# A change to a kernel

A Trainium2 kernel in raw Bass. Each change is traced through the code before it is run; then its result is given, and at the end why.

## The inputs

From the reference program:

~~~python
kernel_name = 'mk_adj_resnorm_d4_adj_r2_64a9f6'
~~~

The reference program's inputs, by name, type and shape:

~~~text
x: float32 [64, 128, 128]
adj: int32 [64, 128, 128]
nodemask: float32 [64, 128]
L0_gnn_W_fwd: float32 [128, 128]
L0_gnn_W_bwd: float32 [128, 128]
L0_gnn_W_loop: float32 [128, 128]
L0_gnn_Wg_fwd: float32 [128, 128]
L0_gnn_Wg_bwd: float32 [128, 128]
L0_gnn_Wg_loop: float32 [128, 128]
L0_gnn_b_fwd: float32 [39, 128]
L0_gnn_b_bwd: float32 [39, 128]
L0_gnn_b_loop: float32 [1, 128]
L0_gnn_bg_fwd: float32 [39, 128]
L0_gnn_bg_bwd: float32 [39, 128]
L0_gnn_bg_loop: float32 [1, 128]
L1_gnn_W: float32 [128, 128]
L1_gnn_a_1: float32 [128, 1]
L1_gnn_a_2: float32 [128, 1]
L1_gnn_a_12: float32 [128, 128]
L1_gnn_W_1: float32 [128, 128]
L1_gnn_W_2: float32 [128, 128]
L2_gnn_Wq: float32 [128, 128]
L2_gnn_bq: float32 [128]
L2_gnn_Wk: float32 [128, 128]
L2_gnn_bk: float32 [128]
L2_gnn_Wv: float32 [128, 128]
L2_gnn_bv: float32 [128]
L2_gnn_Wo: float32 [128, 128]
L2_gnn_bo: float32 [128]
L3_gnn_W: float32 [128, 128]
L3_gnn_a: float32 [32]
~~~

## The kernel

This version passes the check below. Parts that the changes do not touch are left out, as marked.

~~~python
from contextlib import ExitStack
import concourse.bass as bass
from concourse import mybir
F32 = mybir.dt.float32
BF16 = mybir.dt.bfloat16
I32 = mybir.dt.int32
ALU = mybir.AluOpType
ACT = mybir.ActivationFunctionType
AX = mybir.AxisListType
GRAPHS, N, D = 64, 128, 128
G = 4
BATCHES = GRAPHS // G
W = G * D
HEADS = 8
HD = D // HEADS
HP = 32
HQ = 4
UNITS = G * HEADS // HQ
ALPHA = 0.2
EPS = 1e-5
MASKED = -1e30
REL_LAST = 40
RELS = REL_LAST - 1
def need(eng, sem, value):
    if not isinstance(value, int) or value > 0:
        eng.wait_ge(sem, value)
def need_or(eng, sem, value, before, count):
    if isinstance(value, int) and value <= 0:
        eng.wait_ge(before, count)
    else:
        eng.wait_ge(sem, value)
def real(b):
    return not isinstance(b, int) or 0 <= b < BATCHES
def every_batch(eng, body, before=False, after=0):
    for b in range(-1 if before else 0, 4):
        body(b, b % 2, b // 2)
    with eng.Fori(2, BATCHES // 2 - 1) as turn:
        body(2 * turn, 0, turn)
        body(2 * turn + 1, 1, turn)
    for b in range(BATCHES - 2, BATCHES + after):
        body(b, b % 2, b // 2)
def build(nc, t, out, layers=4):
    ctx = ExitStack()
    with ctx:
        def sb(name, shape, dt=F32):
            return ctx.enter_context(nc.sbuf_tensor(name, shape, dt))
        sems = {}
        def sem(name):
            if name not in sems:
                sems[name] = ctx.enter_context(nc.semaphore(name))
            return sems[name]
        bank = [ctx.enter_context(nc.psum_tensor(f"bank{i}", [128, 512], F32)) for i in range(8)]
        def cols(i, n=D):
            return slice(i * n, i * n + n)
        identf = sb("identf", [128, 128])
        identb = sb("identb", [128, 128], BF16)
# ... lines 57 to 60 left out
        NAT = ["L0_gnn_W_loop", "L0_gnn_Wg_loop", "L1_gnn_W", "L1_gnn_a_12", "L2_gnn_Wq", "L2_gnn_Wk",
# ... lines 62 to 64 left out
        nat = {n: nat_all[:, cols(i)] for i, n in enumerate(NAT)}
# ... lines 66 to 83 left out
        wo_pad = sb("wo_pad", [128, HEADS * HP])
        woT_pad = sb("woT_pad", [128, 2 * D])
        a3_prod = sb("a3_prod", [128, 2 * D])
        a3_sum = sb("a3_sum", [128, 2 * HEADS])
        a3_w = sb("a3_w", [128, 128])
        X = sb("X", [128, GRAPHS * D])
        mask1 = sb("mask1", [128, GRAPHS * N], BF16)
        mask2 = sb("mask2", [128, GRAPHS * N], BF16)
# ... lines 92 to 97 left out
        xT = [sb(f"xT{s}", [128, W]) for s in range(2)]
# ... lines 99 to 119 left out
        vx = [sb(f"vx{s}", [128, G * HEADS * HP]) for s in range(2)]
        P = [sb(f"P{i}", [128, HQ * N]) for i in range(4)]
# ... lines 122 to 126 left out
        rd3 = [sb(f"rd3{i}", [128, HEADS]) for i in range(2)]
        oT = [sb(f"oT{i}", [128, 2 * N]) for i in range(2)]
        eT = [sb(f"eT{s}", [128, W], BF16) for s in range(2)]
        er = sb("er", [128, W])
        block = ctx.enter_context(nc.Block())
        def v3(ap, a):
            return ap.rearrange("p (a c) -> p a c", a=a)
        def over(ap, shape):
            return ap.broadcast_to(shape)
        def x_of(b):
            return X[:, bass.ts(b, W)]
        def heads_of(mask, b, g):
            return mask[:, bass.ts(G * b + g, N)].unsqueeze(1).broadcast_to([128, HQ, N])
        prep = []
        def add(dst, lhsT, rhs=None, after=-1):
            prep.append((dst, lhsT, rhs, after))
            return len(prep) - 1
# ... lines 144 to 166 left out
        STEPS = GRAPHS * (RELS + 1)
        def if_general(eng, body):
            eng.wait_ge(sem("flag_set"), 1)
            value = eng.value_load(flag[0:1, 0:1], min_val=0, max_val=1)
            with eng.If(value > 0):
                eng.wait_ge(sem("L0_norm_done"), BATCHES)
                body(eng)
                eng.wait_ge(sem("G_kept"), 16 * GRAPHS)
        def general_steps(eng, step, bias=None):
            step(0, 0, True, 0)
            with eng.Fori(1, GRAPHS) as g:
                step(g, g, True, 0)
            with eng.Fori(0, RELS) as r:
                if bias:
                    bias(r)
                with eng.Fori(0, GRAPHS) as g:
                    step(GRAPHS * (r + 1) + g, g, False, r)
        def general_sync(sp):
            def body(sp):
                def bias(r):
                    sp.wait_ge(sem("G_hg"), GRAPHS * (r + 1))
                    for i, n in enumerate(("b_fwd", "bg_fwd", "b_bwd", "bg_bwd")):
                        src = t[f"L0_gnn_{n}"][bass.ds(r, 1), :].rearrange("a d -> (a d)").partition_broadcast(128)
                        sp.dma_start(gbias[:, cols(i)], src).then_inc(sem("G_bias"), 16)
                def load(i, g, loop, r):
                    need(sp, sem("G_sum"), i)
                    sp.dma_start(gx, t["x"][bass.ds(g, 1)].rearrange("g n d -> (g n) d")).then_inc(sem("G_x"), 16)
                    sp.dma_start(ga, t["adj"][bass.ds(g, 1)].rearrange("g n d -> (g n) d")).then_inc(sem("G_adj"), 16)
                general_steps(sp, load, bias)
                def again(g):
                    sp.wait_ge(sem("G_sum"), STEPS)
                    need(sp, sem("G_y"), g)
                    sp.dma_start(gx, t["x"][bass.ds(g, 1)].rearrange("g n d -> (g n) d")).then_inc(sem("G_x"), 16)
                    sp.wait_ge(sem("G_norm"), g + 1)
                    sp.dma_start(X[:, bass.ts(g, D)], xn[0][:, 0:D]).then_inc(sem("G_kept"), 16)
# ... lines 202 to 218 left out
                def bias(r):
                    dve.wait_ge(sem("G_onehot"), GRAPHS * (r + 1))
                    dve.wait_ge(sem("G_bias"), 64 * (r + 1))
                    nc.vector.tensor_scalar(rel[:], rel[:], 1.0, None, ALU.add).then_inc(sem("G_rel"), 1)
# ... lines 223 to 265 left out
        def general_act(act):
            def body(act):
                def step(i, g, loop, r):
                    act.wait_ge(sem("G_hg"), i + 1)
                    gate = v3(ghg, 4)[:, 1:(2 if loop else 4):2, :]
                    nc.scalar.activation(gate, gate, ACT.Sigmoid).then_inc(sem("G_gate"), 1)
                general_steps(act, step)
            if_general(act, body)
# ... lines 274 to 298 left out
            def body(pool):
                def norm(g):
                    need(pool, sem("G_kept"), 16 * g)
                    pool.wait_ge(sem("G_stats"), g + 1)
                    nc.gpsimd.tensor_tensor(gln[:, 2:3], gln[:, 1:2], neghalf[:, 0:1], ALU.pow)
                    pool.drain()
                    nc.gpsimd.tensor_scalar(xn[0][:, 0:D], yb[0][:, 0:D], gln[:, 0:1], gln[:, 2:3], ALU.add, ALU.mult)\
                      .then_inc(sem("G_norm"), 1)
                norm(0)
                with pool.Fori(1, GRAPHS) as g:
                    norm(g)
            if_general(pool, body)
        @block.sync
        def _(sp):
            def load(b, s, turn):
                need(sp, sem("L0_y_done"), b - 1)
                need(sp, sem("L0_masks_done"), b - 1)
                sp.dma_start(v3(xs[s][:], G), t["x"][bass.ts(b, G)].rearrange("g n d -> n g d"))\
                  .then_inc(sem(f"x_loaded{s}"), 16)
                sp.dma_start(v3(adj[s][:], G), t["adj"][bass.ts(b, G)].rearrange("g n m -> n g m"))\
                  .then_inc(sem(f"adj_loaded{s}"), 16)
            def keep(L, b, s, turn):
                sp.wait_ge(sem(f"L{L}_norm_done"), b + 1)
                if L < layers - 1:
                    sp.dma_start(x_of(b), xn[s][:]).then_inc(sem(f"L{L}_kept{s}"), 16)
                else:
                    sp.dma_start(out[bass.ts(b, G)].rearrange("g n d -> n g d"), v3(xn[s][:], G))\
                      .then_inc(sem(f"L{L}_kept{s}"), 16)
            def layer(L, load, lag):
                def both(b, s, turn):
                    if real(b):
                        load(b, s, turn)
                    if real(b - lag):
                        keep(L, b - lag, (s + lag) % 2, turn)
                every_batch(sp, both)
                for b in range(BATCHES, BATCHES + lag):
                    both(b, b % 2, b // 2)
            def stage(L):
                def load(b, s, turn):
                    if isinstance(b, int) and b < 2:
                        sp.wait_ge(sem("L0_y_done" if L == 1 else f"L{L - 1}_xT_mm"), BATCHES - 1 + b)
                        free = None
                    else:
                        free = sp.snap(b - 1)
                        sp.wait_ge(sem(f"L{L}_xT_mm"), free)
                    sp.wait_ge(sem(f"L{L - 1}_kept{s}"), 16 * (turn + 1))
                    sp.dma_start(xs[s][:], x_of(b)).then_inc(sem(f"L{L}_staged{s}"), 16)
                return load
            layer(0, load, 2)
            general_sync(sp)
            for L, lag in ((1, 4), (2, 4), (3, 4)):
                if L < layers:
                    layer(L, stage(L), lag)
            for s in range(2):
                sp.wait_ge(sem(f"L{layers - 1}_kept{s}"), 16 * BATCHES // 2)
        def norm_pool(pool, L, b, s, turn):
            if isinstance(b, int) and b < 2:
                if L > 0:
                    pool.wait_ge(sem(f"L{L - 1}_kept{s}"), 16 * BATCHES // 2)
            else:
                pool.wait_ge(sem(f"L{L}_kept{s}"), 16 * turn)
            pool.wait_ge(sem(f"L{L}_stats_done"), b + 1)
            nc.gpsimd.tensor_tensor(ln[s][:, 2 * G:3 * G], ln[s][:, G:2 * G], neghalf[:], ALU.pow)
            pool.drain()
            for g in range(G):
                last = nc.gpsimd.tensor_scalar(xn[s][:, cols(g)], yb[s][:, cols(g)], ln[s][:, g:g + 1],
                                               ln[s][:, 2 * G + g:2 * G + g + 1], ALU.add, ALU.mult)
            last.then_inc(sem(f"L{L}_norm_done"), 1)
        def y_slot_free(dve, L, b):
            if isinstance(b, int) and b < 2:
                if L > 0:
                    dve.wait_ge(sem(f"L{L - 1}_norm_done"), BATCHES - 1 + b)
            else:
                dve.wait_ge(sem(f"L{L}_norm_done"), b - 1)
        def stats_dve(dve, L, b, s):
            dve.wait_ge(sem(f"L{L}_y_done"), b + 1)
            for g in range(G):
                nc.vector.bn_stats(bn[s][:, cols(g, 6)], yb[s][:, cols(g)])
            dve.drain()
            for g in range(G):
                nc.vector.bn_aggr(mv[s][:, cols(g, 2)], bn[s][:, cols(g, 6)])
            dve.drain()
            m = v3(mv[s][:], G)
            nc.vector.tensor_scalar(ln[s][:, 0:G], m[:, :, 0], -1.0, None, ALU.mult)
            nc.vector.tensor_scalar(ln[s][:, G:2 * G], m[:, :, 1], EPS, None, ALU.add)\
              .then_inc(sem(f"L{L}_stats_done"), 1)
        @block.gpsimd
        def _(pool):
            nc.gpsimd.memset(identf[:], 0.0)
            nc.gpsimd.memset(sel1[:], 0.0)
            nc.gpsimd.memset(sel2[:], 0.0)
            nc.gpsimd.memset(headmask[:], 1.0)
            nc.gpsimd.memset(neghalf[:], -0.5).then_inc(sem("pool_set"), 1)
            steps = 1
            pool.wait_ge(sem("pool_set"), steps)
            def select(out_, pattern, base, op=ALU.not_equal, fill=1.0, step=1):
                nonlocal steps
                nc.gpsimd.affine_select(out=out_, in_=out_, compare_op=op, fill=fill, base=base,
                                        pattern=pattern, channel_multiplier=step).then_inc(sem("pool_set"), 1)
                steps += 1
                pool.wait_ge(sem("pool_set"), steps)
            select(identf[:], [[-1, 128]], 0)
            nc.gpsimd.tensor_copy(identb[:], identf[:]).then_inc(sem("ident"), 1)
            select(headmask[:], [[-HD, HEADS]], 0, ALU.is_ge, 0.0)
            select(headmask[:], [[HD, HEADS]], HD - 1, ALU.is_ge, 0.0, -1)
            for part in range(3):
                select(sel2[:].rearrange("p (h c) -> p h c", h=HEADS), [[-1, HEADS], [0, 128]], -32 * part)
                select(sel1[:].rearrange("p (h c) -> p h c", h=HEADS), [[-1, HEADS], [0, 128]], -32 * part - HEADS)
            nc.gpsimd.memset(er[:, 0:1], 0.0).then_inc(sem("pool_ready"), 1)
            def layer0(b, s, turn):
                pool.wait_ge(sem("L0_gate"), b + 1)
                need(pool, sem("L0_z_mm"), b - 1)
                hgv = v3(hg[s][:], 2 * G)
                nc.gpsimd.tensor_tensor(v3(vals[s][:], G), hgv[:, 0:2 * G:2, :], hgv[:, 1:2 * G:2, :], ALU.mult)\
                  .then_inc(sem("L0_vals"), 1)
                if real(b - 1):
                    norm_pool(pool, 0, b - 1, 1 - s, turn - 1 + s)
            every_batch(pool, layer0)
            norm_pool(pool, 0, BATCHES - 1, 1, BATCHES // 2 - 1)
            general_pool(pool)
            if layers > 1:
                every_batch(pool, lambda b, s, turn: norm_pool(pool, 1, b, s, turn))
            if layers > 2:
                def layer2(b, s, turn):
                    if real(b + 1):
                        pool.wait_ge(sem("L2_k"), b + 2)
                        need(pool, sem("L2_s_mm"), UNITS * b)
                        nc.gpsimd.tensor_tensor(kexp[:, cols((1 - s) * HEADS, W)], kT[:],
                                                headmask[:, 0:1].broadcast_to([128, W]), ALU.mult)
                        for h in range(1, HEADS):
                            last = nc.gpsimd.tensor_scalar(kexp[:, cols((1 - s) * HEADS + h, W)], kT[:],
                                                           headmask[:, h:h + 1], 1.0, ALU.mult, ALU.mult)
                        last.then_inc(sem("L2_kexp"), 1)
                    if real(b - 1):
                        norm_pool(pool, 2, b - 1, 1 - s, turn - 1 + s)
                every_batch(pool, layer2, before=True, after=1)
            if layers > 3:
                def layer3(b, s, turn):
                    for u in range(UNITS):
                        if real(b):
                            pool.wait_ge(sem("L3_max"), UNITS * b + u + 1)
                            nc.gpsimd.tensor_tensor(v3(P[u % 4][:], HQ), v3(P[u % 4][:], HQ),
                                                    nmx[u % 4][:].unsqueeze(2).broadcast_to([128, HQ, N]), ALU.add)\
                              .then_inc(sem("L3_less_max"), 1)
                        if u == 1 and real(b - 2):
                            norm_pool(pool, 3, b - 2, s, turn - 1)
                every_batch(pool, layer3, after=2)
        @block.scalar
        def _(act):
            def row(ap, n):
                return ap.rearrange("a n -> (a n)").partition_broadcast(128) if len(ap.shape) == 2 else ap.partition_broadcast(128)
            def col(ap):
                return ap.rearrange("n a -> n a") if len(ap.shape) == 2 else ap.unsqueeze(1)
# ... lines 452 to 458 left out
            for dst, src in loads:
                act.dma_start(dst, src).then_inc(sem("params"), 16)
            sems["n_params"] = 16 * len(loads)
            act.wait_ge(sem("params"), 16 * len(loads))
            nc.scalar.mul(qk_bias[:, 2:3], qk_bias[:, 0:1], HD ** -0.5).then_inc(sem("bq_scaled"), 1)
            def layer0(b, s, turn):
                act.wait_ge(sem("L0_xT_mm"), b + 1)
                need(act, sem("L0_hg_mm"), b - 1)
                nc.scalar.copy(xT[s][:], bank[0][:]).then_inc(sem("L0_xT"), 1)
                act.wait_ge(sem("L0_hg"), b + 1)
                g = v3(hg[s][:], 2 * G)[:, 1:2 * G:2, :]
                nc.scalar.activation(g, g, ACT.Sigmoid).then_inc(sem("L0_gate"), 1)
# ... lines 471 to 501 left out
            def copy_pT(L, b, u, lag):
                bb, uu = b + (u - lag) // UNITS, (u - lag) % UNITS
                if real(bb):
                    act.wait_ge(sem(f"L{L}_pT_mm"), UNITS * bb + uu + 1)
                    need(act, sem(f"L{L}_pv_mm"), UNITS * bb + uu - 1)
                    nc.scalar.copy(pT[uu % 2][:], bank[2 + uu % 2][:]).then_inc(sem(f"L{L}_pT"), 1)
            def copy_oT(L, b, u, lag):
                if (u - lag) % 2 == 0:
                    bb, g = b + (u - lag) // UNITS, (u - lag) % UNITS // 2
                    if real(bb):
                        act.wait_ge(sem(f"L{L}_pv_mm"), UNITS * bb + 2 * g + 2)
                        need(act, sem(f"L{L}_out_mm"), G * bb + g - 1)
                        nc.scalar.copy(oT[g % 2][:], bank[6][:, cols(g % 2, 2 * N)]).then_inc(sem(f"L{L}_oT"), 1)
            def layer2(b, s, turn):
                for u in range(UNITS):
                    if u == 6 and real(b + 1):
                        act.wait_ge(sem("L2_q_mm"), b + 2)
                        need(act, sem("L2_s_mm"), UNITS * b)
                        nc.scalar.activation(qT[1 - s], bank[4][:], ACT.Identity, bias=qk_bias[:, 2:3],
                                             scale=HD ** -0.5).then_inc(sem("L2_q"), 1)
                    copy_oT(2, b, u, 5)
                    if real(b):
                        U = UNITS * b + u
# ... lines 525 to 532 left out
                every_batch(act, layer2, before=True, after=1)
            def layer3(b, s, turn):
                for u in range(UNITS):
                    if u == 2 and real(b + 1):
                        act.wait_ge(sem("L3_xT_mm"), b + 2)
                        need(act, sem("L3_wh_mm"), b)
                        nc.scalar.copy(xT[1 - s][:], bank[4][:]).then_inc(sem("L3_xT"), 1)
                    if u == 7 and real(b + 1):
                        act.wait_ge(sem("L3_wh_mm"), b + 2)
                        need(act, sem("L3_pv_mm"), UNITS * b)
                        nc.scalar.copy(vx[1 - s][:].rearrange("p (g h c) -> p g h c", g=G, h=HEADS)[:, :, :, 0:HD],
                                       bank[4][:].rearrange("p (g h c) -> p g h c", g=G, h=HEADS)).then_inc(sem("L3_wh"), 1)
                    if real(b):
                        U = UNITS * b + u
                        act.wait_ge(sem("L3_s_mm"), U + 1)
                        need(act, sem("L3_leaky"), U - 1)
                        nc.scalar.mul(t3[u % 2][:], bank[u % 2][:], ALPHA).then_inc(sem("L3_scaled"), 1)
                    copy_oT(3, b, u, 6)
                    bb, uu = b + (u - 1) // UNITS, (u - 1) % UNITS
                    if real(bb):
                        act.wait_ge(sem("L3_less_max"), UNITS * bb + uu + 1)
                        nc.scalar.activation(P[uu % 4][:], P[uu % 4][:], ACT.Exp).then_inc(sem("L3_exp"), 1)
                    copy_pT(3, b, u, 3)
            if layers > 3:
                every_batch(act, layer3, before=True, after=1)
        @block.vector
        def _(dve):
            for s in range(2):
                nc.vector.memset(vx[s][:], 0.0)
            nc.vector.memset(wo_pad[:], 0.0)
            nc.vector.memset(a3_w[:], 0.0).then_inc(sem("dve_set"), 1)
            dve.wait_ge(sem("dve_set"), 1)
            for s in range(2):
                nc.vector.memset(vx[s][:].rearrange("p (a c) -> p a c", c=HP)[:, :, HD:HD + 1], 1.0)
# ... lines 567 to 569 left out
            for half in range(2):
                nc.vector.tensor_tensor(v3(a3_prod[:, cols(half)], HEADS), v3(nat["L3_gnn_W"], HEADS),
                                        a3_row[:, cols(half, HD)].unsqueeze(1).broadcast_to([128, HEADS, HD]), ALU.mult)\
                  .then_inc(sem("dve_set"), 1)
            dve.wait_ge(sem("dve_set"), 3)
            nc.vector.tensor_reduce(a3_sum[:], v3(a3_prod[:], 2 * HEADS), AX.X, ALU.add).then_inc(sem("dve_set"), 1)
            dve.wait_ge(sem("dve_set"), 4)
            for part in range(3):
                nc.vector.tensor_copy(a3_w[:, 32 * part:32 * part + HEADS], a3_sum[:, HEADS:2 * HEADS])
                nc.vector.tensor_copy(a3_w[:, 32 * part + HEADS:32 * part + 2 * HEADS], a3_sum[:, 0:HEADS])\
                  .then_inc(sem("dve_set"), 1)
            for i, (dst, *_) in enumerate(prep):
                dve.wait_ge(sem("prep_mm"), i + 1)
                nc.vector.tensor_copy(dst, bank[i % 4][:, 0:dst.shape[-1]]).then_inc(sem("prep"), 1)
            def l0_front(b, s, turn):
                dve.wait_ge(sem(f"adj_loaded{s}"), 16 * (turn + 1))
# ... lines 586 to 597 left out
            def l0_back(b, s):
                dve.wait_ge(sem("L0_z_mm"), b + 1)
                y_slot_free(dve, 0, b)
                nc.vector.scalar_tensor_tensor(yb[s][:], bank[3][:], 0.0, xs[s][:], ALU.max, ALU.add)\
                  .then_inc(sem("L0_y_done"), 1)
                stats_dve(dve, 0, b, s)
            def layer0(b, s, turn):
                l0_front(b, s, turn)
                if real(b - 1):
                    l0_back(b - 1, 1 - s)
# ... lines 608 to 610 left out
            def layer1(b, s, turn):
                if real(b):
                    dve.wait_ge(sem("L1_xT_mm"), b + 1)
                    need(dve, sem("L1_z_mm"), b - 1)
                    nc.vector.tensor_copy(xT[s][:], bank[0][:]).then_inc(sem("L1_xT"), 1)
                if real(b - 1):
                    dve.wait_ge(sem("L1_exp"), b)
# ... lines 618 to 639 left out
            def layer2(b, s, turn):
                for u in range(UNITS):
                    if real(b):
                        U = UNITS * b + u
# ... lines 644 to 647 left out
                    if u == 2 and real(b + 1):
                        dve.wait_ge(sem("L2_xT_mm"), b + 2)
                        need(dve, sem("L2_v_mm"), b)
                        nc.vector.tensor_copy(xT[1 - s][:], bank[4][:]).then_inc(sem("L2_xT"), 1)
                    if u == 4 and real(b + 1):
                        dve.wait_ge(sem("L2_k_mm"), b + 2)
# ... lines 654 to 664 left out
                    if real(bb):
                        U = UNITS * bb + uu
                        dve.wait_ge(sem("L2_exp"), U + 1)
                        nc.vector.reciprocal(rd[uu % 4][:], den[uu % 4][:]).then_inc(sem("L2_rden"), 1)
                        dve.wait_ge(sem("L2_rden"), U + 1)
                        nc.vector.tensor_tensor(v3(P[uu % 4][:], HQ), v3(P[uu % 4][:], HQ),
# ... lines 671 to 682 left out
                        stats_dve(dve, 2, b - 1, 1 - s)
            if layers > 2:
                every_batch(dve, layer2, before=True, after=1)
            def layer3(b, s, turn):
                for u in range(UNITS):
                    if real(b):
                        U = UNITS * b + u
                        dve.wait_ge(sem("L3_scaled"), U + 1)
                        need(dve, sem("L3_pT_mm"), U - 3)
                        nc.vector.tensor_tensor(P[u % 4][:], bank[u % 2][:], t3[u % 2][:], ALU.max)\
                          .then_inc(sem("L3_leaky"), 1)
                        dve.wait_ge(sem("L3_leaky"), U + 1)
                        need(dve, sem("L3_less_max"), U - 3)
                        nc.vector.tensor_reduce(nmx[u % 4][:], v3(P[u % 4][:], HQ), AX.X, ALU.max, negate=True)\
                          .then_inc(sem("L3_max"), 1)
                    if u == 4 and real(b + 1):
                        dve.wait_ge(sem("L3_e_mm"), b + 2)
                        need(dve, sem("L3_s_mm"), UNITS * b)
                        dst = eT[1 - s]
                        nc.vector.tensor_copy(dst[:], bank[5][:]).then_inc(sem("L3_part"), 1)
                        dve.wait_ge(sem("L3_part"), 4 * (b + 1) + 1)
                        nc.vector.tensor_tensor(er[:], bank[5][:], dst[:], ALU.subtract).then_inc(sem("L3_part"), 1)
                        dve.wait_ge(sem("L3_part"), 4 * (b + 1) + 2)
                        nc.vector.tensor_copy(dst[32:64, :], er[32:64, :])
                        nc.vector.tensor_copy(dst[64:96, :], er[64:96, :]).then_inc(sem("L3_part"), 1)
                        dve.wait_ge(sem("L3_part"), 4 * (b + 1) + 3)
                        nc.vector.tensor_tensor(er[64:96, :], er[64:96, :], dst[64:96, :], ALU.subtract)\
                          .then_inc(sem("L3_part"), 1)
                        dve.wait_ge(sem("L3_part"), 4 * (b + 1) + 4)
                        nc.vector.tensor_copy(dst[64:96, :], er[64:96, :]).then_inc(sem("L3_e"), 1)
                    if u % 2 == 0:
                        bb, g = b + (u - 8) // UNITS, u // 2
                        if real(bb):
                            o = bank[7][:, cols(g % 2, 2 * N)].rearrange("p (h c) -> p h c", h=HEADS)
                            dve.wait_ge(sem("L3_out_mm"), G * bb + g + 1)
                            if g == 0:
                                y_slot_free(dve, 3, bb)
                            nc.vector.reciprocal(rd3[g % 2][:], o[:, :, HD]).then_inc(sem("L3_rden"), 1)
                            dve.wait_ge(sem("L3_rden"), G * bb + g + 1)
                            nc.vector.tensor_tensor(v3(yb[1 - s][:, cols(g)], HEADS), o[:, :, 0:HD],
                                                    rd3[g % 2][:].unsqueeze(2).broadcast_to([128, HEADS, HD]), ALU.mult)\
                              .then_inc(sem("L3_out"), 1)
                    if u == 7 and real(b - 1):
                        dve.wait_ge(sem("L3_out"), G * b)
                        nc.vector.tensor_tensor(yb[1 - s][:], yb[1 - s][:], x_of(b - 1), ALU.add)\
                          .then_inc(sem("L3_y_done"), 1)
                        stats_dve(dve, 3, b - 1, 1 - s)
            if layers > 3:
                every_batch(dve, layer3, before=True, after=1)
        @block.tensor
        def _(pe):
            mm = nc.tensor.matmul
# ... lines 735 to 745 left out
            pe.wait_ge(sem("prep"), len(prep))
            pe.wait_ge(sem("pool_ready"), 1)
            def transposes(dst, src, n):
                for i in range(n):
                    last = nc.tensor.transpose(dst[:, cols(i)], src[:, cols(i)], identf[:])
                return last
            def l0_front(b, s, turn):
                pe.wait_ge(sem(f"x_loaded{s}"), 16 * (turn + 1))
                need(pe, sem("L0_xT"), b)
                transposes(bank[0], xs[s], G).then_inc(sem("L0_xT_mm"), 1)
                pe.wait_ge(sem("L0_xT"), b + 1)
                need(pe, sem("L0_hg"), b)
                for g in range(G):
                    last = mm(bank[1 + g // 2][:, cols(g % 2, 2 * D)], xT[s][:, cols(g)], hg_w["loop"][:], start=True, stop=True)
                last.then_inc(sem("L0_hg_mm"), 1)
            def l0_back(b, s):
                pe.wait_ge(sem("L0_vals"), b + 1)
                pe.wait_ge(sem("L0_loopm"), b + 1)
                need(pe, sem("L0_y_done"), b)
                for g in range(G):
                    last = mm(bank[3][:, cols(g)], loopm[s][:, cols(g)], vals[s][:, cols(g)], start=True, stop=True)
                last.then_inc(sem("L0_z_mm"), 1)
            def layer0(b, s, turn):
                l0_front(b, s, turn)
                if real(b - 1):
                    l0_back(b - 1, 1 - s)
# ... lines 772 to 808 left out
            def transpose_p(L, b, u, lag, ready):
                bb, uu = b + (u - lag) // UNITS, (u - lag) % UNITS
                if real(bb):
                    U = UNITS * bb + uu
                    pe.wait_ge(sem(ready), U + 1)
                    need(pe, sem(f"L{L}_pT"), U - 1)
                    transposes(bank[2 + uu % 2], P[uu % 4], HQ).then_inc(sem(f"L{L}_pT_mm"), 1)
            def p_times_v(L, b, s, u, lag):
                bb, uu = b + (u - lag) // UNITS, (u - lag) % UNITS
                ss = (s + (u - lag) // UNITS) % 2
                if real(bb):
                    g, hq = uu // 2, uu % 2
                    pe.wait_ge(sem(f"L{L}_pT"), UNITS * bb + uu + 1)
                    if hq == 0:
                        need(pe, sem(f"L{L}_oT"), G * bb + g)
                    if uu == 0:
                        pe.wait_ge(sem("L2_v" if L == 2 else "L3_wh"), bb + 1)
                    for j in range(HQ):
                        last = mm(bank[6][HP * j:HP * j + HP, cols(2 * (g % 2) + hq)],
                                  vx[ss][:, cols(HEADS * g + HQ * hq + j, HP)], pT[uu % 2][:, cols(j)],
                                  start=True, stop=True)
                    last.then_inc(sem(f"L{L}_pv_mm"), 1)
            def layer2(b, s, turn):
                for u in range(UNITS):
                    if real(b):
                        U = UNITS * b + u
# ... lines 835 to 840 left out
                        kh = v3(kexp[:, cols(s, HEADS * W)], HEADS)[:, HQ * hq:HQ * hq + HQ, cols(g)]
                        mm(bank[u % 2][:], qT[s][:, cols(g)], kh, start=False, stop=True).then_inc(sem("L2_s_mm"), 1)
                    if real(b + 1):
                        if u == 1:
                            pe.wait_ge(sem(f"L2_staged{1 - s}"), 16 * (turn + 1 if s == 0 else turn + 2))
                            need(pe, sem("L2_q"), b + 1)
                            transposes(bank[4], xs[1 - s], G).then_inc(sem("L2_xT_mm"), 1)
                        if u == 3:
                            pe.wait_ge(sem("L2_xT"), b + 2)
                            need_or(pe, sem("L2_v"), b + 1, sem("L1_elu"), BATCHES)
                            mm(bank[5][:], kT_w[:], xT[1 - s][:], start=True, stop=True).then_inc(sem("L2_k_mm"), 1)
                        if u == 5:
                            mm(bank[4][:], qT_w[:], xT[1 - s][:], start=True, stop=True).then_inc(sem("L2_q_mm"), 1)
                        if u == 7:
                            pe.wait_ge(sem("L2_k"), b + 2)
# ... lines 856 to 872 left out
            def layer3(b, s, turn):
                for u in range(UNITS):
                    if real(b):
                        U = UNITS * b + u
                        g, hq = u // 2, u % 2
                        if u == 0:
                            pe.wait_ge(sem("L3_e"), b + 1)
                        need(pe, sem("L3_leaky"), U - 1)
                        mm(bank[u % 2][:], identb[:], heads_of(mask2, b, g), start=True, stop=False)
                        mm(bank[u % 2][:], eT[s][:, cols(g)], sel1[:, cols(hq, HQ * 128)], start=False, stop=False)
                        for j in range(HQ):
                            last = mm(bank[u % 2][:, cols(j)], sel2[:, cols(HQ * hq + j)], eT[s][:, cols(g)],
                                      start=False, stop=j == HQ - 1)
                        last.then_inc(sem("L3_s_mm"), 1)
                    if real(b + 1):
                        if u == 1:
                            pe.wait_ge(sem(f"L3_staged{1 - s}"), 16 * (turn + 1 if s == 0 else turn + 2))
                            need(pe, sem("L3_wh"), b + 1)
                            transposes(bank[4], xs[1 - s], G).then_inc(sem("L3_xT_mm"), 1)
                        if u == 3:
                            pe.wait_ge(sem("L3_xT"), b + 2)
                            need(pe, sem("L3_e"), b + 1)
                            mm(bank[5][:], a3_w[:], xT[1 - s][:], start=True, stop=True).then_inc(sem("L3_e_mm"), 1)
                        if u == 5:
                            for g in range(G):
                                last = mm(bank[4][:, cols(g)], xT[1 - s][:, cols(g)], nat["L3_gnn_W"], start=True, stop=True)
                            last.then_inc(sem("L3_wh_mm"), 1)
                    if u % 2 == 1:
                        bb, g = b + (u - 7) // UNITS, (u - 7) % UNITS // 2
                        if real(bb):
                            pe.wait_ge(sem("L3_oT"), G * bb + g + 1)
                            need_or(pe, sem("L3_out"), G * bb + g, sem("L2_out"), BATCHES)
                            transposes(bank[7][:, cols(g % 2, 2 * N)], oT[g % 2], 2).then_inc(sem("L3_out_mm"), 1)
                    transpose_p(3, b, u, 3, "L3_exp")
                    p_times_v(3, b, s, u, 4)
            if layers > 3:
                every_batch(pe, layer3, before=True, after=1)
def kernel(**inputs):
    import numpy as np
    import concourse.bacc as bacc
    from concourse.bass_utils import run_bass_kernel_spmd
    nc = bacc.Bacc("TRN2", target_bir_lowering=False, num_devices=1)
    arrays, handles = {}, {}
    for name, value in inputs.items():
        a = np.ascontiguousarray(value)
        arrays[f"in_{name}"] = a
        handles[name] = nc.dram_tensor(f"in_{name}", a.shape, mybir.dt.from_np(a.dtype), kind="ExternalInput").ap()
    out = nc.dram_tensor("out", (GRAPHS, N, D), F32, kind="ExternalOutput").ap()
    build(nc, handles, out)
    result = run_bass_kernel_spmd(nc, [arrays], core_ids=[0])
    return result.results[0]["out"]
~~~

## The check

Each version is built for the chip and then run in the instruction-level simulator with its race detector on. The run must end, and the outputs must be finite and agree with the reference within bounds. A version can fail by a data race, a semaphore race, a deadlock, NaN or inf, wrong values, a read of memory that it has not written, or a refusal by the build. The simulator fills memory that was never written with NaN and refuses most reads of bytes that still belong to an earlier tile.

## Change 1, to the kernel above

~~~diff
--- before.py
+++ after.py
@@ -85,7 +85,7 @@
         woT_pad = sb("woT_pad", [128, 2 * D])
         a3_prod = sb("a3_prod", [128, 2 * D])
         a3_sum = sb("a3_sum", [128, 2 * HEADS])
-        a3_w = sb("a3_w", [128, 128])
+        wh_w = sb("wh_w", [128, D + 2 * HEADS])
         X = sb("X", [128, GRAPHS * D])
         mask1 = sb("mask1", [128, GRAPHS * N], BF16)
         mask2 = sb("mask2", [128, GRAPHS * N], BF16)
@@ -127,7 +127,8 @@
         rd3 = [sb(f"rd3{i}", [128, HEADS]) for i in range(2)]
         oT = [sb(f"oT{i}", [128, 2 * N]) for i in range(2)]
         eT = [sb(f"eT{s}", [128, W], BF16) for s in range(2)]
-        er = sb("er", [128, W])
+        er = sb("er", [128, G * 2 * HEADS])
+        ep = sb("ep", [128, G * 128], BF16)
         block = ctx.enter_context(nc.Block())
         def v3(ap, a):
             return ap.rearrange("p (a c) -> p a c", a=a)
@@ -351,7 +352,7 @@
                     layer(L, stage(L), lag)
             for s in range(2):
                 sp.wait_ge(sem(f"L{layers - 1}_kept{s}"), 16 * BATCHES // 2)
-        def norm_pool(pool, L, b, s, turn):
+        def norm_pow(pool, L, b, s, turn):
             if isinstance(b, int) and b < 2:
                 if L > 0:
                     pool.wait_ge(sem(f"L{L - 1}_kept{s}"), 16 * BATCHES // 2)
@@ -360,20 +361,26 @@
             pool.wait_ge(sem(f"L{L}_stats_done"), b + 1)
             nc.gpsimd.tensor_tensor(ln[s][:, 2 * G:3 * G], ln[s][:, G:2 * G], neghalf[:], ALU.pow)
             pool.drain()
-            for g in range(G):
+        def norm_scale(L, s, graphs):
+            for g in graphs:
                 last = nc.gpsimd.tensor_scalar(xn[s][:, cols(g)], yb[s][:, cols(g)], ln[s][:, g:g + 1],
                                                ln[s][:, 2 * G + g:2 * G + g + 1], ALU.add, ALU.mult)
-            last.then_inc(sem(f"L{L}_norm_done"), 1)
+            if g == G - 1:
+                last.then_inc(sem(f"L{L}_norm_done"), 1)
+        def norm_pool(pool, L, b, s, turn):
+            norm_pow(pool, L, b, s, turn)
+            norm_scale(L, s, range(G))
         def y_slot_free(dve, L, b):
             if isinstance(b, int) and b < 2:
                 if L > 0:
                     dve.wait_ge(sem(f"L{L - 1}_norm_done"), BATCHES - 1 + b)
             else:
                 dve.wait_ge(sem(f"L{L}_norm_done"), b - 1)
-        def stats_dve(dve, L, b, s):
+        def stats_nodes(dve, L, b, s, graphs):
             dve.wait_ge(sem(f"L{L}_y_done"), b + 1)
-            for g in range(G):
+            for g in graphs:
                 nc.vector.bn_stats(bn[s][:, cols(g, 6)], yb[s][:, cols(g)])
+        def stats_done(dve, L, s):
             dve.drain()
             for g in range(G):
                 nc.vector.bn_aggr(mv[s][:, cols(g, 2)], bn[s][:, cols(g, 6)])
@@ -382,6 +389,9 @@
             nc.vector.tensor_scalar(ln[s][:, 0:G], m[:, :, 0], -1.0, None, ALU.mult)
             nc.vector.tensor_scalar(ln[s][:, G:2 * G], m[:, :, 1], EPS, None, ALU.add)\
               .then_inc(sem(f"L{L}_stats_done"), 1)
+        def stats_dve(dve, L, b, s):
+            stats_nodes(dve, L, b, s, range(G))
+            stats_done(dve, L, s)
         @block.gpsimd
         def _(pool):
             nc.gpsimd.memset(identf[:], 0.0)
@@ -404,7 +414,7 @@
             for part in range(3):
                 select(sel2[:].rearrange("p (h c) -> p h c", h=HEADS), [[-1, HEADS], [0, 128]], -32 * part)
                 select(sel1[:].rearrange("p (h c) -> p h c", h=HEADS), [[-1, HEADS], [0, 128]], -32 * part - HEADS)
-            nc.gpsimd.memset(er[:, 0:1], 0.0).then_inc(sem("pool_ready"), 1)
+            nc.gpsimd.memset(ep[:], 0.0).then_inc(sem("pool_ready"), 1)
             def layer0(b, s, turn):
                 pool.wait_ge(sem("L0_gate"), b + 1)
                 need(pool, sem("L0_z_mm"), b - 1)
@@ -440,8 +450,11 @@
                             nc.gpsimd.tensor_tensor(v3(P[u % 4][:], HQ), v3(P[u % 4][:], HQ),
                                                     nmx[u % 4][:].unsqueeze(2).broadcast_to([128, HQ, N]), ALU.add)\
                               .then_inc(sem("L3_less_max"), 1)
-                        if u == 1 and real(b - 2):
-                            norm_pool(pool, 3, b - 2, s, turn - 1)
+                        if real(b - 2):
+                            if u == 5:
+                                norm_pow(pool, 3, b - 2, s, turn - 1)
+                            if u >= 6:
+                                norm_scale(3, s, (2 * (u - 6), 2 * (u - 6) + 1))
                 every_batch(pool, layer3, after=2)
         @block.scalar
         def _(act):
@@ -533,34 +546,41 @@
                 every_batch(act, layer2, before=True, after=1)
             def layer3(b, s, turn):
                 for u in range(UNITS):
-                    if u == 2 and real(b + 1):
-                        act.wait_ge(sem("L3_xT_mm"), b + 2)
-                        need(act, sem("L3_wh_mm"), b)
-                        nc.scalar.copy(xT[1 - s][:], bank[4][:]).then_inc(sem("L3_xT"), 1)
-                    if u == 7 and real(b + 1):
-                        act.wait_ge(sem("L3_wh_mm"), b + 2)
-                        need(act, sem("L3_pv_mm"), UNITS * b)
-                        nc.scalar.copy(vx[1 - s][:].rearrange("p (g h c) -> p g h c", g=G, h=HEADS)[:, :, :, 0:HD],
-                                       bank[4][:].rearrange("p (g h c) -> p g h c", g=G, h=HEADS)).then_inc(sem("L3_wh"), 1)
                     if real(b):
                         U = UNITS * b + u
                         act.wait_ge(sem("L3_s_mm"), U + 1)
                         need(act, sem("L3_leaky"), U - 1)
                         nc.scalar.mul(t3[u % 2][:], bank[u % 2][:], ALPHA).then_inc(sem("L3_scaled"), 1)
-                    copy_oT(3, b, u, 6)
-                    bb, uu = b + (u - 1) // UNITS, (u - 1) % UNITS
+                    bb, uu = b + (u - 2) // UNITS, (u - 2) % UNITS
                     if real(bb):
                         act.wait_ge(sem("L3_less_max"), UNITS * bb + uu + 1)
                         nc.scalar.activation(P[uu % 4][:], P[uu % 4][:], ACT.Exp).then_inc(sem("L3_exp"), 1)
                     copy_pT(3, b, u, 3)
+                    copy_oT(3, b, u, 6)
+                    if real(b + 1):
+                        if u == 1:
+                            act.wait_ge(sem("L3_xT_mm"), b + 2)
+                            need(act, sem("L3_wh_mm"), b + 1)
+                            nc.scalar.copy(xT[1 - s][:], bank[4][:]).then_inc(sem("L3_xT"), 1)
+                        if u == 5:
+                            act.wait_ge(sem("L3_wh_mm"), b + 2)
+                            need(act, sem("L3_pv_mm"), UNITS * b)
+                            for i in range(2):
+                                last = nc.scalar.copy(
+                                    vx[1 - s][:, cols(i, 2 * HEADS * HP)].rearrange("p (g h c) -> p g h c", g=2, h=HEADS)[:, :, :, 0:HD],
+                                    v3(bank[4 + i][:], 2)[:, :, 0:D].rearrange("p g (h c) -> p g h c", h=HEADS))
+                            last.then_inc(sem("L3_wh"), 1)
+                        if u == 7:
+                            act.wait_ge(sem("L3_eT_mm"), b + 2)
+                            need(act, sem("L3_s_mm"), UNITS * b)
+                            nc.scalar.copy(eT[1 - s][:], bank[5][:].bitcast(BF16)[:, 0:W]).then_inc(sem("L3_eT"), 1)
             if layers > 3:
                 every_batch(act, layer3, before=True, after=1)
         @block.vector
         def _(dve):
             for s in range(2):
                 nc.vector.memset(vx[s][:], 0.0)
-            nc.vector.memset(wo_pad[:], 0.0)
-            nc.vector.memset(a3_w[:], 0.0).then_inc(sem("dve_set"), 1)
+            nc.vector.memset(wo_pad[:], 0.0).then_inc(sem("dve_set"), 1)
             dve.wait_ge(sem("dve_set"), 1)
             for s in range(2):
                 nc.vector.memset(vx[s][:].rearrange("p (a c) -> p a c", c=HP)[:, :, HD:HD + 1], 1.0)
@@ -574,10 +594,9 @@
             dve.wait_ge(sem("dve_set"), 3)
             nc.vector.tensor_reduce(a3_sum[:], v3(a3_prod[:], 2 * HEADS), AX.X, ALU.add).then_inc(sem("dve_set"), 1)
             dve.wait_ge(sem("dve_set"), 4)
-            for part in range(3):
-                nc.vector.tensor_copy(a3_w[:, 32 * part:32 * part + HEADS], a3_sum[:, HEADS:2 * HEADS])
-                nc.vector.tensor_copy(a3_w[:, 32 * part + HEADS:32 * part + 2 * HEADS], a3_sum[:, 0:HEADS])\
-                  .then_inc(sem("dve_set"), 1)
+            nc.vector.tensor_copy(wh_w[:, 0:D], nat["L3_gnn_W"])
+            nc.vector.tensor_copy(wh_w[:, D:D + HEADS], a3_sum[:, HEADS:2 * HEADS])
+            nc.vector.tensor_copy(wh_w[:, D + HEADS:], a3_sum[:, 0:HEADS])
             for i, (dst, *_) in enumerate(prep):
                 dve.wait_ge(sem("prep_mm"), i + 1)
                 nc.vector.tensor_copy(dst, bank[i % 4][:, 0:dst.shape[-1]]).then_inc(sem("prep"), 1)
@@ -683,6 +702,23 @@
                         stats_dve(dve, 2, b - 1, 1 - s)
             if layers > 2:
                 every_batch(dve, layer2, before=True, after=1)
+            def split_e(dve, b, n):
+                def part(k):
+                    return v3(ep[:], G)[:, :, 32 * k:32 * k + 2 * HEADS]
+                rest = v3(er[:], G)
+                if n == 0:
+                    dve.wait_ge(sem("L3_wh_mm"), b + 1)
+                    for i in range(2):
+                        last = nc.vector.tensor_copy(rest[:, 2 * i:2 * i + 2, :], v3(bank[4 + i][:], 2)[:, :, D:D + 2 * HEADS])
+                else:
+                    dve.wait_ge(sem("L3_split"), 6 * b + n)
+                    if n == 1:
+                        need(dve, sem("L3_eT_mm"), b)
+                    if n % 2 == 1:
+                        last = nc.vector.tensor_copy(part(n // 2), rest)
+                    else:
+                        last = nc.vector.tensor_tensor(rest, rest, part(n // 2 - 1), ALU.subtract)
+                last.then_inc(sem("L3_split"), 1)
             def layer3(b, s, turn):
                 for u in range(UNITS):
                     if real(b):
@@ -691,25 +727,15 @@
                         need(dve, sem("L3_pT_mm"), U - 3)
                         nc.vector.tensor_tensor(P[u % 4][:], bank[u % 2][:], t3[u % 2][:], ALU.max)\
                           .then_inc(sem("L3_leaky"), 1)
+                    if u in (3, 4, 5) and real(b + 1):
+                        split_e(dve, b + 1, 2 * u - 5)
+                    if real(b):
                         dve.wait_ge(sem("L3_leaky"), U + 1)
                         need(dve, sem("L3_less_max"), U - 3)
                         nc.vector.tensor_reduce(nmx[u % 4][:], v3(P[u % 4][:], HQ), AX.X, ALU.max, negate=True)\
                           .then_inc(sem("L3_max"), 1)
-                    if u == 4 and real(b + 1):
-                        dve.wait_ge(sem("L3_e_mm"), b + 2)
-                        need(dve, sem("L3_s_mm"), UNITS * b)
-                        dst = eT[1 - s]
-                        nc.vector.tensor_copy(dst[:], bank[5][:]).then_inc(sem("L3_part"), 1)
-                        dve.wait_ge(sem("L3_part"), 4 * (b + 1) + 1)
-                        nc.vector.tensor_tensor(er[:], bank[5][:], dst[:], ALU.subtract).then_inc(sem("L3_part"), 1)
-                        dve.wait_ge(sem("L3_part"), 4 * (b + 1) + 2)
-                        nc.vector.tensor_copy(dst[32:64, :], er[32:64, :])
-                        nc.vector.tensor_copy(dst[64:96, :], er[64:96, :]).then_inc(sem("L3_part"), 1)
-                        dve.wait_ge(sem("L3_part"), 4 * (b + 1) + 3)
-                        nc.vector.tensor_tensor(er[64:96, :], er[64:96, :], dst[64:96, :], ALU.subtract)\
-                          .then_inc(sem("L3_part"), 1)
-                        dve.wait_ge(sem("L3_part"), 4 * (b + 1) + 4)
-                        nc.vector.tensor_copy(dst[64:96, :], er[64:96, :]).then_inc(sem("L3_e"), 1)
+                    if u in (2, 3, 4) and real(b + 1):
+                        split_e(dve, b + 1, 2 * u - 4)
                     if u % 2 == 0:
                         bb, g = b + (u - 8) // UNITS, u // 2
                         if real(bb):
@@ -726,9 +752,15 @@
                         dve.wait_ge(sem("L3_out"), G * b)
                         nc.vector.tensor_tensor(yb[1 - s][:], yb[1 - s][:], x_of(b - 1), ALU.add)\
                           .then_inc(sem("L3_y_done"), 1)
-                        stats_dve(dve, 3, b - 1, 1 - s)
+                    if real(b - 2):
+                        if u == 1:
+                            stats_nodes(dve, 3, b - 2, s, (0, 1))
+                        if u == 3:
+                            stats_nodes(dve, 3, b - 2, s, (2, 3))
+                        if u == 5:
+                            stats_done(dve, 3, s)
             if layers > 3:
-                every_batch(dve, layer3, before=True, after=1)
+                every_batch(dve, layer3, before=True, after=2)
         @block.tensor
         def _(pe):
             mm = nc.tensor.matmul
@@ -876,7 +908,7 @@
                         U = UNITS * b + u
                         g, hq = u // 2, u % 2
                         if u == 0:
-                            pe.wait_ge(sem("L3_e"), b + 1)
+                            pe.wait_ge(sem("L3_eT"), b + 1)
                         need(pe, sem("L3_leaky"), U - 1)
                         mm(bank[u % 2][:], identb[:], heads_of(mask2, b, g), start=True, stop=False)
                         mm(bank[u % 2][:], eT[s][:, cols(g)], sel1[:, cols(hq, HQ * 128)], start=False, stop=False)
@@ -884,27 +916,32 @@
                             last = mm(bank[u % 2][:, cols(j)], sel2[:, cols(HQ * hq + j)], eT[s][:, cols(g)],
                                       start=False, stop=j == HQ - 1)
                         last.then_inc(sem("L3_s_mm"), 1)
+                    transpose_p(3, b, u, 3, "L3_exp")
                     if real(b + 1):
-                        if u == 1:
+                        if u == 0:
                             pe.wait_ge(sem(f"L3_staged{1 - s}"), 16 * (turn + 1 if s == 0 else turn + 2))
                             need(pe, sem("L3_wh"), b + 1)
                             transposes(bank[4], xs[1 - s], G).then_inc(sem("L3_xT_mm"), 1)
-                        if u == 3:
+                        if u == 2:
                             pe.wait_ge(sem("L3_xT"), b + 2)
-                            need(pe, sem("L3_e"), b + 1)
-                            mm(bank[5][:], a3_w[:], xT[1 - s][:], start=True, stop=True).then_inc(sem("L3_e_mm"), 1)
-                        if u == 5:
+                            need(pe, sem("L3_eT"), b + 1)
                             for g in range(G):
-                                last = mm(bank[4][:, cols(g)], xT[1 - s][:, cols(g)], nat["L3_gnn_W"], start=True, stop=True)
+                                last = mm(v3(bank[4 + g // 2][:], 2)[:, g % 2, 0:D + 2 * HEADS], xT[1 - s][:, cols(g)], wh_w[:],
+                                          start=True, stop=True)
                             last.then_inc(sem("L3_wh_mm"), 1)
+                        if u == 6:
+                            pe.wait_ge(sem("L3_split"), 6 * (b + 2))
+                            pe.wait_ge(sem("L3_wh"), b + 2)
+                            for g in range(G):
+                                last = nc.tensor.transpose(bank[5][:].bitcast(BF16)[:, cols(g)], ep[:, cols(g)], identb[:])
+                            last.then_inc(sem("L3_eT_mm"), 1)
+                    p_times_v(3, b, s, u, 4)
                     if u % 2 == 1:
                         bb, g = b + (u - 7) // UNITS, (u - 7) % UNITS // 2
                         if real(bb):
                             pe.wait_ge(sem("L3_oT"), G * bb + g + 1)
                             need_or(pe, sem("L3_out"), G * bb + g, sem("L2_out"), BATCHES)
                             transposes(bank[7][:, cols(g % 2, 2 * N)], oT[g % 2], 2).then_inc(sem("L3_out_mm"), 1)
-                    transpose_p(3, b, u, 3, "L3_exp")
-                    p_times_v(3, b, s, u, 4)
             if layers > 3:
                 every_batch(pe, layer3, before=True, after=1)
 def kernel(**inputs):
~~~

### Trace

1. Hunks in order.
 - `a3_w` becomes `wh_w` [128,144]. `er` shrinks to [128,64] and `ep` [128,512] BF16 is new.
 - `norm_pool` splits into `norm_pow` and `norm_scale`; `stats_dve` splits into `stats_nodes` and `stats_done`.
 - Pool: the memset moves to `ep`. Layer 3 norm of batch b-2 runs at u=5, 6, 7.
 - ACT layer 3: exp lag goes 1 to 2. xT copy is at u=1, vx copy from banks 4 and 5 at u=5, new eT copy at u=7.
 - DVE setup: `wh_w` filled, three `dve_set` increments gone.
 - DVE layer 3: `split_e` with `L3_split`, stats lagged by two, `after=2`.
 - PE: waits on `L3_eT`; xT transposes at u=0, wh matmuls into banks 4 and 5 at u=2, BF16 transposes into bank 5 at u=6; `transpose_p` and `p_times_v` moved up.

2. Space and names. Per partition `er` falls from 2048 to 256 bytes, `ep` adds 1024 and `wh_w` adds 64, so the sum shrinks. No printed line still uses `a3_w`, `L3_e`, `L3_e_mm` or `L3_part`.

3. Setup counts. `dve_set` is 1 after `wo_pad`, 3 after the two halves, 4 after the reduce: the printed waits 1, 3, 4 are met. It used to reach 7. No printed line waits for 5 to 7. Lines 735 to 745 of the PE setup are left out and are not judged.
 Who orders `wh_w` before PE reads it? The DVE writes it before the prep copies, and PE waits `sem("prep"), len(prep)`; the DVE queue is strict FIFO.

4. Values. `mm(..., xT[1 - s][:, cols(g)], wh_w[:])` gives [nodes,144]: 128 columns of Wh, then `a3_sum[8:16]`, then `a3_sum[0:8]`, the order `a3_w` had. Two graphs per bank sit at columns 0 and 256, each ending at 144 or 400 of 512. Each matmul has start=True and stop=True, so nothing accumulates when bits are cleared.
 `ep` gets the three BF16 parts at columns 32k to 32k+15 of each graph; the rest stays zero from the Pool memset. Transposed, rows 32k+h match `sel1` and `sel2`.

5. Operand rules. The transpose output is `bank[5][:].bitcast(BF16)[:, cols(g)]`, the input dtype, as PSUM permits for transposes. Runs are 128 even, unit-step elements, so the pair-writing rule lands each in place. 4 × 128 BF16 is 1024 bytes of the 2048. ACT may read any dtype from PSUM. No new Pool operand is in PSUM.

6. `split_e` counts. For batch 0, at b=-1: n=0 waits `L3_wh_mm` 1; n=1..5 wait split 1..5; the last makes 6. PE at u=6 waits `6 * (b + 2)` = 6. For batch 5 the waits are 31..35 and PE wants 36. DVE order is n=0 at u=2, n=1 and 2 at u=3, 3 and 4 at u=4, 5 at u=5, as needed.
 Could n=0 overwrite `er` while n=5 of the previous batch reads it? It waits for the next `L3_wh_mm`, which PE issues after having waited for the previous six splits. Could n=1 overwrite `ep` before its transposes? `need(dve, sem("L3_eT_mm"), b)` covers that.

7. Banks 4 and 5. PE at iteration b, u=0 writes bank 4 after `L3_wh` ≥ b+1; the DVE reads of that bank ended before the earlier u=6 split wait. At u=2, `L3_xT` ≥ b+2 frees bank 4 and `L3_eT` ≥ b+1 frees bank 5. At u=6, the split and `L3_wh` waits free bank 5.
 At b=-1 both zero-valued needs are skipped. Are layer 2's readers finished? PE's own `p_times_v` waited on `L2_v` 16 earlier; the other layer 2 lines are partly left out.

8. ACT and DVE reading the same bank. The vx copy at ACT u=5 and split n=0 at DVE u=2 both wait for `L3_wh_mm`. The Trainium skill's PSUM page counts reads against reads of two engines in one bank and quadrant as a collision.
 For b≥0: ACT at u=5 first waits `L3_less_max` for unit 3, Pool waited `L3_max` of unit 3, and the DVE issues that reduce after n=1 waited on the n=0 increment. So n=0 has finished.
 For b=-1 no unit is real, so ACT goes from `L3_wh_mm` 1 straight to the copy, and the DVE likewise to n=0. Nothing orders those two reads. They change no data between them; whether the check counts two reads as a conflict is not stated. The DVE still has its layer 2 statistics to finish, which may separate them. This remains open.

9. ACT and PE cycle, iteration b. PE u=0 needs `L3_eT` b+1, from ACT iteration b-1 u=7, fed by PE u=6, fed by DVE u=5 and ACT u=5. PE u=6 sits before no item those need: DVE u=5 wants pT of unit 1, transposed at PE u=4. ACT exp at u handles unit u-2, PE transposes unit u-3, ACT copies pT of u-3, PE multiplies u-4: each precedes its consumer.
 ACT copies oT of g at u=2g+6 after pv at PE u=2g+5; PE writes g+1 at u=2g+6 after `L3_oT`. The out transpose at u=2g+7 follows. With `p_times_v` ahead of it, it still waits `L3_oT`, available by then.

10. ACT slots. The xT copy needs `L3_wh_mm` b+1, met at PE iteration b-1 u=2. vx needs `L3_pv_mm` 8b, whose last is PE u=3. eT needs `L3_s_mm` 8b, all of batch b-1. Each covers the last reader of its slot.

11. Norm lag. Stats of b-2 run at DVE u=1, 3, 5 after `L3_y_done` b-1, made at iteration b-1 u=7. Pool at u=5 first releases unit 5, then waits for the stats; the DVE posts `L3_max` for unit 5 before them. Graphs 0,1 and 2,3 are scaled at u=6 and 7; only the latter increments.
 Reuse of `yb` for batch b at iteration b+1 waits for `L3_norm_done` ≥ b-1, that is through b-2. `ln` is covered by the same wait. `norm_pow` at b=4 waits `kept0` 16, batch 0's store.
 Last trips: DVE and Pool both reach b=17, where batch 15 is finished; b-1=16 is not real.
 SP's keep of b-4 needs the norm from Pool iteration b-2, before PE iteration b needs stage b+1. No cycle.

12. Forecast. No certain fault appears. The riskiest new access is the pair of reads of banks 4 and 5 by ACT and DVE: ordered for b≥0 by `L3_less_max`, unordered only in the prologue and read against read. A refused bank conflict there is the main way to fail; the unseen setup waits come second. A pass is more likely.

Verdict before the run: it passes the check (chance of passing: 70 in 100).

### Result

The version failed with a data race.

~~~text
PsumBankConflict: PSUM bank conflict (core 0): Activation READ(bank4) and the earlier DVE READ(bank4) both use PSUM bank 4, partitions 0-31, and nothing orders them: the earlier instruction is DVE instruction #1204 and engine Activation is only synchronized with DVE instructions through #1203.
Prior Instruction I-4493 : DVE TensorCopy wait:S[L3_wh_mm]>=1 out=[dt.float32@er_set:[[64, 128], [1, 32]]] in=[dt.float32@bank4_set+128:[[512, 128], [256, 2], [1, 16]]] 
Current Instruction I-2265 : ACT TensorCopy wait:S[L3_wh_mm]>=1 out=[dt.float32@vx0_set:[[1024, 128], [32, 16], [1, 16]]] in=[dt.float32@bank4_set:[[512, 128], [256, 2], [1, 128]]] 
~~~

## Trying a fix

Step 8 of the trace left this pair open. At b=-1 the ACT vx copy (I-2265) and the DVE copy of split n=0 (#1204, I-4493) share only `L3_wh_mm` ≥ 1. ACT must wait for the n=0 increment, `L3_split` ≥ 6 * (b + 1) + 1.

~~~diff
--- before.py
+++ after.py
@@ -566,4 +566,5 @@
                             act.wait_ge(sem("L3_wh_mm"), b + 2)
                             need(act, sem("L3_pv_mm"), UNITS * b)
+                            act.wait_ge(sem("L3_split"), 6 * (b + 1) + 1)
                             for i in range(2):
                                 last = nc.scalar.copy(
~~~

The wait asks for 1 at b=-1 and 7 at b=0, the n=0 count of batch b+1, so both bank reads by the DVE precede the vx copy. DVE u=2 needs nothing from ACT u=5, so no cycle appears. No space or new increment is added. The remaining risk is a later fault hidden by the stop in the prologue, such as the BF16 transpose or the left-out layer 2 lines; a pass is clearly more likely. Chance of passing: 84 in 100.

The patched version passed the check.

The run confirms that the patched version passes; it was not run on a chip. The patch cures the fault. For b ≥ 0 the reads were already ordered, so the wait adds order only in the prologue, where the two reads can no longer overlap. Nothing of the change is given up. "DVE u=2 needs nothing from ACT u=5" holds within one iteration: the matmuls whose result DVE u=2 reads come after PE's wait for the previous iteration's `L3_wh`.

## Why change 1 failed

The rule comes from the message: two engines may not use the same PSUM bank and partitions unordered, even for two reads. Before the change ACT read the Wh result in `bank[4]` and the DVE read the scores in `bank[5]`, so the shared bank did not arise.

A chip would be harmed when the reads overlap (not run): the Trainium skill's PSUM page reports that ScalarE and VectorE reads colliding in one bank and quadrant raise `PSUM_COLLISION`, mostly returning wrong data.

The trace in hindsight. Step 8 found the exact pair and wrote "Nothing orders those two reads", then left the finding open. It said that they "change no data between them" and that the check's view of two reads "is not stated". The first holds only for what the bank stores: by the PSUM page the step itself cites, colliding readers mostly get wrong data. The second is true of the check's text, but the result shows that the check counts such a pair of reads as a data race. The remark that layer 2 statistics "may separate them" relied on timing, which orders nothing. Step 12 then weighed the pair as the main risk yet forecast a pass.

Step 8's argument for `b` ≥ 0 holds: the reduce of unit 3 follows n = 1, and ACT waits for `L3_less_max` of that unit.

To carry over. When a change packs results for ACT and the DVE into one PSUM bank on the same partitions, check that the two reads are ordered by more than a shared wait on the producer, above all in a prologue where the steady-state waits are skipped; disjoint columns and read-only access do not excuse it.
